# Selective-scan Mamba block with group and layer norm, then linear attention

A Trainium2 kernel in raw Bass, and a series of changes to it. Each change is traced through the code, then its result is given.

The first stage runs a setup block that loads weights and takes group-norm statistics, then a main block in which every engine walks the same `chunk_loop` over 16 token chunks. Each chunk has 128 slots, 8 inner tiles `j` by 16 states `n`; body `c` scans chunk `c`, prepares chunk `c + 1` (normalisation, input projection, convolution, SiLU) and projects chunk `c - 1`. DVE runs the recurrences into the ring `hs`, GpSimd multiplies them into the ring `hc`, and PE sums the 16 states of a tile in `y_ps`. ACT supplies the exponentials, the tanh and softplus parts and the carries. Counting semaphores such as `h_ready`, `hc_ready`, `n_summed`, `y_skip` and `xs_ready` order the engines in the main block, and the second stage runs three passes per batch in the same style.

## The inputs

The reference program's inputs, by name, type and shape:

~~~text
x: float32 [2, 512, 64, 64]
L0_conv_ln_w: float32 [512]
L0_conv_ln_b: float32 [512]
L0_conv_in_proj_w: float32 [2048, 512]
L0_conv_conv_w: float32 [1024, 4]
L0_conv_conv_b: float32 [1024]
L0_conv_x_proj_w: float32 [64, 1024]
L0_conv_dt_proj_w: float32 [1024, 32]
L0_conv_dt_proj_b: float32 [1024]
L0_conv_A_log: float32 [1024, 16]
L0_conv_D_skip: float32 [1024]
L0_conv_out_proj_w: float32 [512, 1024]
L1_conv_w_qkv: float32 [1536, 512]
L1_conv_w_out: float32 [512, 512]
L1_conv_b_out: float32 [512]
~~~

## The kernel

This version passes the check below. Parts that the changes do not touch are left out, as marked.

~~~python
import concourse.bass as bass
from concourse import mybir
from concourse.alu_op_type import AluOpType
from contextlib import ExitStack
FP32 = mybir.dt.float32
FP32R = mybir.dt.float32r
ALU = mybir.AluOpType
ACT = mybir.ActivationFunctionType
AX = mybir.AxisListType
P = 128
BATCH, DIM, TOKENS = 2, 512, 4096
CT = DIM // P
T = 512
CB = TOKENS // T
CHUNKS = BATCH * CB
INNER, STATE, TAPS, RANK = 1024, 16, 4, 32
JT = INNER // P
STEPS = JT * STATE
GROUP = DIM // 32
LN_EPS = 1e-5
GN_EPS = 1e-5
H_RING, HC_RING, DA_RING = 8, 4, 3
SUM_LAG = 2
NORM, MEAN, CENTER = (4, 5, 9, 10), (6, 7, 10, 11), 15
SQUARE, VARIANCE = (17, 20), (17, 18, 20, 21)
RSTD, NEWTON, SCALE, AFFINE = 24, 26, 27, 29
OUT_MM = (tuple(range(6, 14)), (17, *range(20, 27)), tuple(range(27, 35)), (33, *range(36, 43)))
OUT_ADD = (17, 30, 39, 47)
IN_MM = tuple(42 + 8 * t for t in range(JT))
TAP3, CONV, TANH, SILU = 6, 8, 10, 12
X_MM, DBL, DT_SPLIT = (107, 108, 109, 111), 113, 114
DT_MM, SP_ABS, SP_EXP, SP_ROUND, SP_LN, SP_REST, SP_SUM, SP_DELTA = 14, 1, 3, 4, 6, 7, 9, 10
DT_MM7, SP_ABS7, SP_EXP7, SP_ROUND7, SP_LN7, SP_REST7, SP_SUM7, SP_DELTA7 = 3, 6, 7, 8, 9, 10, 11, 12
Z_MM, Z_TANH, Z_SILU = (2, 2, 2, 3), 8, 11
Y_SKIP, Y_GATE = 3, 5
def wait(engine, sem, value):
    if isinstance(value, int) and value <= 0:
        return
    engine.wait_ge(sem, value)
def group_coefficients(nc, ctx, block, name, stats, tiles, per_tile, averages, psum, scale, bias):
    mv = ctx.enter_context(nc.sbuf_tensor(f"{name}_mean_var", [P, tiles, 2], FP32))
    gm = ctx.enter_context(nc.sbuf_tensor(f"{name}_group_mean", [P, tiles], FP32))
    dev = ctx.enter_context(nc.sbuf_tensor(f"{name}_spread", [P, tiles], FP32))
    gv = ctx.enter_context(nc.sbuf_tensor(f"{name}_group_var", [P, tiles], FP32))
    tmp = ctx.enter_context(nc.sbuf_tensor(f"{name}_tmp", [P, tiles], FP32))
    v_step = ctx.enter_context(nc.semaphore(f"{name}_v_step"))
    mean_mm = ctx.enter_context(nc.semaphore(f"{name}_mean_mm"))
    var_mm = ctx.enter_context(nc.semaphore(f"{name}_var_mm"))
    a_step = ctx.enter_context(nc.semaphore(f"{name}_a_step"))
    mean_ps, var_ps = psum[:, 0:tiles], psum[:, 64:64 + tiles]
    def vector(dve, done):
        count = [0]
        def step(instruction):
            count[0] += 1
            instruction.then_inc(v_step, 1)
            dve.wait_ge(v_step, count[0])
# ... lines 57 to 73 left out
        step(dve.tensor_tensor(scale, scale, tmp[:, :], ALU.mult))
        dve.scalar_tensor_tensor(bias, gm[:, :], -1.0, scale, ALU.mult, ALU.mult).then_inc(done, 1)
    def tensor(pe):
        pe.wait_ge(v_step, tiles)
        pe.matmul(mean_ps, averages, mv[:, :, 0], start=True, stop=True).then_inc(mean_mm, 1)
        pe.wait_ge(v_step, tiles + 4)
        pe.matmul(var_ps, averages, dev[:, :], start=True, stop=True).then_inc(var_mm, 1)
    def scalar(act):
        act.wait_ge(v_step, tiles + 5)
        act.activation(scale, gv[:, :], ACT.Ln).then_inc(a_step, 1)
        act.wait_ge(a_step, 1)
        act.activation(scale, scale, ACT.Exp, scale=-0.5).then_inc(a_step, 1)
    return vector, tensor, scalar
def mamba_and_linear_attention(nc, x, ln_w, ln_b, in_proj, conv_w, conv_b, x_proj, dt_proj, dt_b, a_log, d_skip,
                               out_proj, qkv, q_rows, w_out1, b_out1, out):
    x_v = x.rearrange("b (ct p) (cb t) -> b cb p ct t", p=P, t=T)
    x2_d = nc.dram_tensor("x2", [BATCH, DIM, TOKENS], FP32).ap()
    x2_v = x2_d.rearrange("b (ct p) (cb t) -> b cb ct p t", p=P, t=T)
    x_tile_v = x.rearrange("b (ct p) (cb t) -> b cb ct p t", p=P, t=T)
    bc_d = nc.dram_tensor("b_and_c_rows", [2 * STATE, T], FP32).ap()
    outer = ExitStack()
    with outer:
        def sb(name, shape, stack=outer, dtype=FP32):
            return stack.enter_context(nc.sbuf_tensor(name, shape, dtype))
        def sem(name):
            return outer.enter_context(nc.semaphore(name))
# ... lines 100 to 103 left out
        with layer0:
# ... lines 105 to 112 left out
            w_ln = sb("w_ln", [P, CT], layer0)
            b_ln = sb("b_ln", [P, CT], layer0)
            neg_a = sb("neg_a", [P, JT, STATE], layer0)
            channel_mean = sb("channel_mean", [P, P], layer0)
            eps = sb("eps", [P, 1], layer0)
            keep_now = sb("keep_now", [P, 2], layer0)
            units = sb("units", [P, 2], layer0)
            one, minus_one = units[:, 0:1], units[:, 1:2]
            keep = sb("keep", [P, CHUNKS + 2], layer0)
            gn_scale = sb("gn_scale", [P, BATCH * CT], layer0)
            gn_bias = sb("gn_bias", [P, BATCH * CT], layer0)
            bc = sb("bc", [P, 2, STATE, T], layer0)
            xs = sb("xs", [P, 2, JT, T], layer0)
            xn = sb("xn", [P, 2, CT, T], layer0)
            sq = sb("sq", [P, 2, T], layer0)
            raw = sb("raw", [P, T + TAPS - 1], layer0)
            zs = sb("zs", [P, T], layer0)
            halo = sb("halo", [P, JT, TAPS - 1], layer0)
            carry = sb("carry", [P, STEPS], layer0)
            sp_e = sb("sp_e", [P, T], layer0)
            sp_w = sb("sp_w", [P, T], layer0)
            sp_l = sb("sp_l", [P, T], layer0)
# ... lines 135 to 140 left out
            banks = [layer0.enter_context(nc.psum_tensor(f"bank{i}", [P, T], FP32)) for i in range(8)]
# ... lines 142 to 156 left out
            with ExitStack() as setup:
# ... lines 158 to 166 left out
                def _(sp):
                    x_rows = x.rearrange("b (ct p) l -> (b ct) p l", p=P)
                    sp.dma_start(w_in[:, :, :], in_proj.rearrange("(ct p) n -> p ct n", p=P)).then_inc(w_in_loaded, 16)
                    sp.dma_start(w_x[:, :, :], x_proj.rearrange("(j p) n -> p j n", p=P)).then_inc(weights_in, 16)
                    sp.dma_start(w_dt_raw, dt_proj).then_inc(weights_in, 16)
                    sp.dma_start(w_conv[:, :, :], conv_w).then_inc(weights_in, 16)
                    sp.dma_start(b_conv[:, :], conv_b).then_inc(weights_in, 16)
                    sp.dma_start(b_dt[:, :], dt_b).then_inc(weights_in, 16)
                    sp.dma_start(skip[:, :], d_skip).then_inc(weights_in, 16)
                    sp.dma_start(w_ln[:, :], ln_w).then_inc(weights_in, 16)
                    sp.dma_start(b_ln[:, :], ln_b).then_inc(weights_in, 16)
                    sp.dma_start(neg_a[:, :, :], a_log).then_inc(weights_in, 16)
                    for i in range(BATCH * CT):
                        wait(sp, stats_done, CB * (i - 1))
                        sp.dma_start(stage[:, i % 2, 0:TOKENS], x_rows[i]).then_inc(xin_stage[i % 2], 16)
                    sp.dma_start(w_out[:, :, :], out_proj.rearrange("(j p) n -> p j n", p=P)).then_inc(w_out_loaded, 16)
                @block.gpsimd
                def _(pool):
                    pool.memset(identity[:, :], 1.0).then_inc(consts, 1)
                    pool.memset(averages[:, :], 1.0 / GROUP).then_inc(consts, 1)
                    pool.memset(channel_mean[:, :], 1.0 / DIM).then_inc(consts, 1)
                    pool.memset(keep[:, :], 1.0).then_inc(consts, 1)
                    pool.memset(halo[:, :, :], 0.0).then_inc(consts, 1)
                    pool.memset(carry[:, :], 0.0).then_inc(consts, 1)
                    pool.memset(eps[:, :], LN_EPS).then_inc(consts, 1)
                    pool.memset(one[:, :], 1.0).then_inc(consts, 1)
                    pool.memset(minus_one[:, :], -1.0).then_inc(consts, 1)
                    pool.wait_ge(consts, 9)
                    pool.affine_select(out=identity[:, :], in_=identity[:, :], compare_op=ALU.is_equal, fill=0.0,
                                       base=0, pattern=[[-1, P]], channel_multiplier=1).then_inc(consts, 1)
                    groups = averages[:, :].rearrange("p (a g) -> p a g", g=GROUP)
                    pool.affine_select(out=groups, in_=groups, compare_op=ALU.is_ge, fill=0.0, base=0,
                                       pattern=[[-GROUP, P // GROUP], [0, GROUP]],
                                       channel_multiplier=1).then_inc(consts, 1)
                    pool.memset(keep[:, CB:CB + 1], 0.0).then_inc(consts, 1)
                    pool.wait_ge(consts, 12)
                    pool.affine_select(out=groups, in_=groups, compare_op=ALU.is_ge, fill=0.0, base=GROUP - 1,
                                       pattern=[[GROUP, P // GROUP], [0, GROUP]],
                                       channel_multiplier=-1).then_inc(consts, 1)
                    pool.wait_ge(w_in_loaded, 16)
                    pool.tensor_scalar(w_in[:, :, INNER:], w_in[:, :, INNER:], 0.5, None, ALU.mult).then_inc(halved, 1)
                    pool.wait_ge(weights_in, 16 * n_weights)
                    pool.tensor_scalar(w_conv[:, :, :], w_conv[:, :, :], 0.5, None, ALU.mult).then_inc(halved, 1)
                    pool.tensor_scalar(b_conv[:, :], b_conv[:, :], 0.5, None, ALU.mult).then_inc(halved, 1)
                    pool.tensor_copy(w_dt[:, :], w_dt_raw).then_inc(dt_high, 1)
                    pool.wait_ge(dt_high, 1)
                    low = slice(2 * RANK, 3 * RANK)
                    pool.tensor_tensor(w_dt[low, :], w_dt_raw[low, :], w_dt[low, :], ALU.subtract).then_inc(halved, 1)
                    pool.wait_ge(halved, 4)
                    pool.wait_ge(a_exp, 1)
                    pool.tensor_scalar(neg_a[:, :, :], neg_a[:, :, :], -1.0, None, ALU.mult).then_inc(halved, 1)
                @block.vector
                def _(dve):
                    for i in range(BATCH * CT):
                        dve.wait_ge(xin_stage[i % 2], 16 * (i // 2 + 1))
                        for k in range(CB):
                            dve.bn_stats(first_stats[:, i, 6 * k:6 * k + 6],
                                         stage[:, i % 2, k * T:(k + 1) * T]).then_inc(stats_done, 1)
                    dve.wait_ge(stats_done, BATCH * CT * CB)
                    gc_vector(dve, gn_done)
                @block.tensor
                def _(pe):
                    pe.wait_ge(consts, 13)
                    gc_tensor(pe)
                @block.scalar
                def _(act):
                    act.wait_ge(weights_in, 16 * n_weights)
                    act.activation(neg_a[:, :, :], neg_a[:, :, :], ACT.Exp).then_inc(a_exp, 1)
                    gc_scalar(act)
# ... lines 236 to 242 left out
            var_mm = sem("var_mm")
            rstd_guess = sem("rstd_guess")
            newton = sem("newton")
            scaled = sem("scaled")
            xn_ready = sem("xn_ready")
            in_mm = sem("in_mm")
            raw_ready = sem("raw_ready")
            tap3 = sem("tap3")
            conv_step = sem("conv_step")
            halo_saved = sem("halo_saved")
            tanh_x = sem("tanh_x")
            xs_ready = sem("xs_ready")
            x_mm = sem("x_mm")
# ... lines 256 to 270 left out
            du_ready = sem("du_ready")
            da_ready = sem("da_ready")
            dbu_ready = sem("dbu_ready")
            h_ready = sem("h_ready")
            hc_ready = sem("hc_ready")
            n_summed = sem("n_summed")
            y_skip = sem("y_skip")
            gated = sem("gated")
            out_mm = sem("out_mm")
            res_loaded = [sem(f"res_loaded{i}") for i in range(2)]
            x2_ready = sem("x2_ready")
            x2_stat = sem("x2_stat")
            x2_stored = [sem(f"x2_stored{i}") for i in range(2)]
            def settle(engine, fence):
                engine.sem_inc(fence, 1)
            def chunk_loop(body):
                def on(engine):
                    body(engine, -1, False, True, False)
                    body(engine, 0, True, True, False)
                    with engine.Fori(1, CHUNKS - 1) as c:
                        body(engine, c, True, True, True)
                    body(engine, CHUNKS - 1, True, False, True)
                    body(engine, CHUNKS, False, False, True)
                return on
            with ExitStack() as main:
                block = main.enter_context(nc.Block())
                def sync_chunk(sp, c, scan, front, project):
                    f = c + 1
                    if project:
# ... lines 300 to 312 left out
                    if front:
                        wait(sp, dbu_ready, STEPS * c + STATE + 1)
                        settle(sp, sp_fence)
                        sp.wait_ge(dbl_ready, f + 1)
# ... lines 317 to 319 left out
                        for n in range(STATE):
                            wait(sp, dbu_ready, STEPS * c + (JT - 1) * STATE + n + 1)
                            wait(sp, hc_ready, STEPS * c + (JT - 1) * STATE + n + 1)
                            for k in range(2):
                                row = STATE * k + n
                                sp.dma_start(bc[:, k, n, :],
                                             bc_d[row:row + 1, :].partition_broadcast(P)).then_inc(bc_loaded[n], 16)
                def scalar_chunk(act, c, scan, front, project):
                    f = c + 1
                    for j in range(JT):
                        for n in range(STATE):
# ... lines 331 to 355 left out
                            if front and slot == RSTD:
# ... lines 357 to 359 left out
                                act.activation(sq[:, 0, :], sq[:, 0, :], ACT.Exp,
                                               scale=-0.5).then_inc(rstd_guess, 1)
                            if front and AFFINE <= slot < AFFINE + CT:
                                ct = slot - AFFINE
# ... lines 364 to 366 left out
                                act.activation(xn[:, f % 2, ct, :], xn[:, f % 2, ct, :], ACT.Identity,
                                               scale=w_ln[:, ct:ct + 1],
                                               bias=b_ln[:, ct:ct + 1]).then_inc(xn_ready, 1)
                            for t in range(JT) if front else ():
                                if slot == IN_MM[t] + TAP3:
                                    act.wait_ge(in_mm, JT * f + t + 1)
                                    wait(act, conv_step, (TAPS - 1) * (JT * f + t))
                                    act.activation(raw[:, TAPS - 1:], in_ps[t % 2][:, :], ACT.Copy)
                                    act.activation(raw[:, 0:TAPS - 1], halo[:, t, :], ACT.Copy).then_inc(raw_ready, 1)
                                    act.wait_ge(raw_ready, JT * f + t + 1)
                                    act.activation(halo[:, t, :], in_ps[t % 2][:, T - 3:T], ACT.Copy,
                                                   scale=keep_now[:, 1:2]).then_inc(halo_saved, 1)
                                    act.wait_ge(halo_saved, JT * f + t + 1)
                                    act.activation(in_ps[t % 2][:, :], in_ps[t % 2][:, :], ACT.Identity,
                                                   scale=w_conv[:, t, TAPS - 1:TAPS],
                                                   bias=b_conv[:, t:t + 1]).then_inc(tap3, 1)
                                if slot == IN_MM[t] + TANH:
                                    act.wait_ge(conv_step, (TAPS - 1) * (JT * f + t + 1))
                                    wait(act, out_mm, CT * c)
                                    settle(act, act_fence)
                                    act.activation(xs[:, f % 2, t, :], in_ps[t % 2][:, :], ACT.Tanh).then_inc(tanh_x, 1)
                            if front and slot == DBL:
                                act.wait_ge(x_mm, f + 1)
                                wait(act, dt_mm, JT * f)
                                wait(act, bc_stored, 16 * f)
                                act.activation(bc_rows, pa[3 * RANK:, :], ACT.Copy)
                                act.activation(dt_rows[:, :], pa[0:3 * RANK, :], ACT.Copy).then_inc(dbl_ready, 1)
                            if front if j == 7 else scan:
                                nt = tile + 1
# ... lines 396 to 404 left out
                                if n == (SP_EXP7 if j == 7 else SP_EXP):
                                    act.wait_ge(sp_exp, 2 * nt + 1)
                                    act.activation(sp_e[:, :], sp_e[:, :], ACT.Exp, scale=-1.0).then_inc(sp_exp, 1)
                                    act.wait_ge(sp_exp, 2 * nt + 2)
                                    act.activation(sp_w[:, :], sp_e[:, :], ACT.Identity,
                                                   bias=one[:, 0:1]).then_inc(sp_step, 1)
                                if n == (SP_ROUND7 if j == 7 else SP_ROUND):
                                    act.wait_ge(sp_step, 2 * nt + 1)
                                    act.activation(sp_w[:, :], sp_w[:, :], ACT.Identity,
                                                   bias=minus_one[:, 0:1]).then_inc(sp_step, 1)
                                if n == (SP_LN7 if j == 7 else SP_LN):
                                    act.activation(sp_l[:, :], sp_e[:, :], ACT.Ln, bias=one[:, 0:1]).then_inc(sp_ln, 1)
                            if scan and n == Z_TANH:
                                act.wait_ge(z_mm, tile + 1)
                                wait(act, gated, tile)
                                act.activation(zs[:, :], pb[:, :], ACT.Tanh).then_inc(tanh_z, 1)
                            if scan and n > 0 or (j > 0 and scan):
                                prev = step - 1
                                col = STATE * j + n - 1
                                act.wait_ge(h_ready, prev + 1)
                                act.activation(carry[:, col:col + 1], hs[:, (n - 1) % H_RING, T - 1:T], ACT.Copy,
                                               scale=keep_now[:, 0:1]).then_inc(carried, 1)
                            if scan and j == 0 and n == 0 and not (isinstance(c, int) and c == 0):
                                act.wait_ge(h_ready, step)
                                act.activation(carry[:, STEPS - 1:STEPS], hs[:, H_RING - 1, T - 1:T], ACT.Copy,
                                               scale=keep_now[:, 0:1]).then_inc(carried, 1)
                            if (scan or front) and j == 0 and n == 0:
                                wait(act, carried, STEPS * c)
                                wait(act, halo_saved, JT * f)
                                act.activation(keep_now[:, :], keep[:, bass.ds(c + 1, 2)], ACT.Copy).then_inc(keep_set, 1)
                                act.wait_ge(keep_set, c + 2)
                            target = slot + 2
                            if scan if target < STEPS else front:
                                jn, nn = target // STATE % JT, target % STATE
                                if nn == 0:
                                    act.wait_ge(delta_ready, tile + 2)
                                wait(act, h_ready, step + (target % STEPS < DA_RING - 1))
                                act.activation(da_ps[target % STEPS % DA_RING][:, :], delta[:, jn % 2, :], ACT.Exp,
                                               scale=neg_a[:, jn, nn:nn + 1]).then_inc(da_ready, 1)
                def vector_chunk(dve, c, scan, front, project):
                    f = c + 1
                    for j in range(JT):
                        for n in range(STATE):
# ... lines 448 to 454 left out
                            if front and slot == NEWTON:
                                dve.wait_ge(rstd_guess, 2 * f + 2)
                                dve.tensor_tensor(sq[:, 1, :], sq[:, 0, :], sq[:, 0, :], ALU.mult).then_inc(newton, 1)
                                dve.wait_ge(newton, 4 * f + 1)
                                dve.scalar_tensor_tensor(sq[:, 1, :], pa[:, :], LN_EPS, sq[:, 1, :], ALU.add,
                                                         ALU.mult).then_inc(newton, 1)
                                dve.wait_ge(newton, 4 * f + 2)
                                dve.tensor_scalar(sq[:, 1, :], sq[:, 1, :], -0.5, 1.5, ALU.mult,
                                                  ALU.add).then_inc(newton, 1)
                                dve.wait_ge(newton, 4 * f + 3)
                                dve.tensor_tensor(sq[:, 0, :], sq[:, 0, :], sq[:, 1, :], ALU.mult).then_inc(newton, 1)
                            if front and slot == SCALE:
                                dve.wait_ge(newton, 4 * f + 4)
                                dve.tensor_tensor(xn[:, f % 2, :, :], xn[:, f % 2, :, :],
                                                  sq[:, 0:1, :].broadcast_to([P, CT, T]),
                                                  ALU.mult).then_inc(scaled, 1)
                            for t in range(JT) if front else ():
                                if slot == IN_MM[t] + CONV:
                                    dve.wait_ge(tap3, JT * f + t + 1)
                                    k = (TAPS - 1) * (JT * f + t)
                                    for s in range(1, TAPS):
                                        wait(dve, conv_step, k + s - 1)
                                        w = w_conv[:, t, TAPS - 1 - s:TAPS - s]
                                        dve.scalar_tensor_tensor(in_ps[t % 2][:, :], raw[:, TAPS - 1 - s:TAPS - 1 - s + T], w,
                                                                 in_ps[t % 2][:, :], ALU.mult,
                                                                 ALU.add).then_inc(conv_step, 1)
                                if slot == IN_MM[t] + SILU:
                                    dve.wait_ge(tanh_x, JT * f + t + 1)
                                    half = xs[:, f % 2, t, :]
                                    dve.scalar_tensor_tensor(half, half, 1.0, in_ps[t % 2][:, :], ALU.add,
                                                             ALU.mult).then_inc(xs_ready, 1)
                            if front and slot == DT_SPLIT:
                                dve.wait_ge(dbl_ready, f + 1)
                                mid = slice(RANK, 2 * RANK)
                                dve.tensor_tensor(dt_rows[mid, :], pa[mid, :], dt_rows[mid, :],
                                                  ALU.subtract).then_inc(dt_split, 1)
                            if scan and n == Z_SILU:
                                dve.wait_ge(tanh_z, tile + 1)
                                dve.scalar_tensor_tensor(zs[:, :], zs[:, :], 1.0, pb[:, :], ALU.add,
                                                         ALU.mult).then_inc(zs_ready, 1)
                            if n == Y_SKIP and ((scan and j > 0) or (project and j == 0)):
                                jp, o = (j - 1) % JT, (c if j > 0 else c - 1)
                                dve.wait_ge(n_summed, STATE * tile)
                                dve.scalar_tensor_tensor(xs[:, o % 2, jp, :], xs[:, o % 2, jp, :], skip[:, jp:jp + 1],
                                                         y_ps[:, :], ALU.mult, ALU.add).then_inc(y_skip, 1)
                            if project and slot in OUT_ADD:
                                ct = OUT_ADD.index(slot)
                                o = c - 1
                                dve.wait_ge(out_mm, CT * o + ct + 1)
                                dve.wait_ge(res_loaded[ct % 2], 16 * (2 * o + ct // 2 + 1))
                                dve.tensor_tensor(xres[:, ct % 2, :], out_ps[ct][:, :], xres[:, ct % 2, :],
                                                  ALU.add).then_inc(x2_ready, 1)
                                dve.wait_ge(x2_ready, CT * o + ct + 1)
                                dve.bn_stats(x2_stats[:, ct, bass.ds(o, 1), :].rearrange("p a s -> p (a s)"),
                                             xres[:, ct % 2, :]).then_inc(x2_stat, 1)
                            last = j == JT - 1 and n == STATE - 1
                            if (scan and not last) or (last and front):
                                nn, jn = (n + 1) % STATE, (j + (n + 1) // STATE) % JT
                                cn = c + 1 if last else c
                                if nn == 0:
                                    wait(dve, dbu_ready, step + 1)
                                    dve.wait_ge(delta_ready, tile + 2)
                                    wait(dve, xs_ready, JT * cn + jn + 1)
                                    dve.tensor_tensor(du_ps[:, :], delta[:, jn % 2, :], xs[:, cn % 2, jn, :],
                                                      ALU.mult).then_inc(du_ready, 1)
                                    dve.wait_ge(du_ready, tile + 2)
                                if jn == 0:
                                    dve.wait_ge(bc_loaded[nn], 32 * (cn + 1))
                                wait(dve, hc_ready, step + 2 - H_RING)
                                wait(dve, carried, step + 2 - H_RING)
                                dve.tensor_tensor(hs[:, nn % H_RING, :], du_ps[:, :], bc[:, 0, nn, :],
                                                  ALU.mult).then_inc(dbu_ready, 1)
                            if scan:
                                dve.wait_ge(da_ready, step + 1)
                                dve.wait_ge(dbu_ready, step + 1)
                                dve.tensor_tensor_scan(hs[:, n % H_RING, :], da_ps[slot % DA_RING][:, :],
                                                       hs[:, n % H_RING, :],
                                                       carry[:, STATE * j + n:STATE * j + n + 1], ALU.mult,
                                                       ALU.add).then_inc(h_ready, 1)
                def gpsimd_chunk(pool, c, scan, front, project):
                    for j in range(JT):
                        for n in range(STATE):
                            tile, slot = JT * c + j, STATE * j + n
                            step = STEPS * c + slot
                            if (front if j == 7 else scan) and n == (SP_REST7 if j == 7 else SP_REST):
                                pool.wait_ge(sp_step, 2 * tile + 4)
                                pool.tensor_tensor(sp_w[:, :], sp_w[:, :], sp_e[:, :], ALU.subtract).then_inc(sp_rest, 1)
                            nt = tile + 1
                            if (front if j == 7 else scan) and n == (SP_SUM7 if j == 7 else SP_SUM):
                                pool.wait_ge(sp_ln, nt + 1)
                                pool.tensor_tensor(sp_m[:, :], sp_m[:, :], sp_l[:, :], ALU.add).then_inc(sp_sum, 1)
                            if (front if j == 7 else scan) and n == (SP_DELTA7 if j == 7 else SP_DELTA):
                                pool.wait_ge(sp_sum, nt + 1)
                                pool.wait_ge(sp_rest, nt + 1)
                                wait(pool, da_ready, STATE * (nt - 1))
                                wait(pool, du_ready, nt - 1)
                                pool.tensor_tensor(delta[:, (j + 1) % 2, :], sp_m[:, :], sp_w[:, :],
                                                   ALU.subtract).then_inc(delta_ready, 1)
                            if n == Y_GATE and ((scan and j > 0) or (project and j == 0)):
                                jp, o = (j - 1) % JT, (c if j > 0 else c - 1)
                                pool.wait_ge(y_skip, tile)
                                pool.wait_ge(zs_ready, tile)
                                pool.tensor_tensor(xs[:, o % 2, jp, :], xs[:, o % 2, jp, :], zs[:, :],
                                                   ALU.mult).then_inc(gated, 1)
                            if scan:
                                pool.wait_ge(h_ready, step + 1)
                                wait(pool, n_summed, step + 1 - HC_RING)
                                pool.tensor_tensor(hc[:, n % HC_RING, :], hs[:, n % H_RING, :], bc[:, 1, n, :],
                                                   ALU.mult).then_inc(hc_ready, 1)
                def tensor_chunk(pe, c, scan, front, project):
                    f = c + 1
                    for j in range(JT):
                        for n in range(STATE):
                            tile, slot = JT * c + j, STATE * j + n
                            step = STEPS * c + slot
                            if front and slot in MEAN:
# ... lines 571 to 576 left out
                                if ct == CT - 1:
                                    mm.then_inc(mean_mm, 1)
                            if front and slot in VARIANCE:
                                ct = VARIANCE.index(slot)
# ... lines 581 to 583 left out
                            for t in range(JT) if front else ():
# ... lines 585 to 587 left out
                                if ct == 0 and t < 2:
                                    pe.wait_ge(xn_ready, CT * (f + 1))
                                    wait(pe, x2_ready, CT * (c - 1) + 3 + t)
                                    if not project:
                                        pe.wait_ge(newton, 4 * f + 2)
                                elif ct == 0:
                                    pe.wait_ge(xs_ready, JT * f + t - 1)
                                mm = pe.matmul(in_ps[t % 2][:, :], w_in[:, ct, t * P:(t + 1) * P], xn[:, f % 2, ct, :],
                                               start=ct == 0, stop=ct == CT - 1)
                                if ct == CT - 1:
                                    mm.then_inc(in_mm, 1)
                            if front and slot in X_MM:
                                k = X_MM.index(slot)
                                if k == 0:
                                    pe.wait_ge(xs_ready, JT * (f + 1) - 1)
                                for t in (2 * k, 2 * k + 1):
                                    pe.wait_ge(xs_ready, JT * f + t + 1)
                                    mm = pe.matmul(pa[:, :], w_x[:, t, :], xs[:, f % 2, t, :], start=t == 0,
                                                   stop=t == JT - 1)
                                if k == 3:
                                    mm.then_inc(x_mm, 1)
                            if n == DT_MM and (scan and j < 6 or front and j == 7):
                                wait(pe, zs_ready, tile + 1 if scan else 0)
                                jd = (j + 2) % JT
                                pe.matmul(pb[:, :], w_dt[:, jd * P:(jd + 1) * P], dt_rows[:, :], start=True,
                                          stop=True).then_inc(dt_mm, 1)
                            if front and j == 7 and n == DT_MM7:
                                pe.wait_ge(dt_split, f + 1)
                                pe.wait_ge(xs_ready, JT * (f + 1))
                                pe.matmul(pout[:, :], w_dt[:, 0:P], dt_rows[:, :], start=True,
                                          stop=True).then_inc(dt_mm, 1)
                            for ct in range(CT) if scan else ():
                                if n != Z_MM[ct]:
                                    continue
                                if ct == 0:
                                    pe.wait_ge(dt_read, tile + 1 + (j < 7))
                                    wait(pe, zs_ready, tile)
                                lo = INNER + j * P
                                mm = pe.matmul(pb[:, :], w_in[:, ct, lo:lo + P], xn[:, c % 2, ct, :], start=ct == 0,
                                               stop=ct == CT - 1)
                                if ct == CT - 1:
                                    mm.then_inc(z_mm, 1)
                            for ct in range(CT) if project else ():
                                if slot not in OUT_MM[ct]:
# ... lines 632 to 643 left out
                                if k == JT - 1:
                                    mm.then_inc(out_mm, 1)
                            if (scan and slot >= SUM_LAG) or (project and slot < SUM_LAG):
                                js, ns = (slot - SUM_LAG) // STATE % JT, (slot - SUM_LAG) % STATE
                                pe.wait_ge(hc_ready, step - SUM_LAG + 1)
                                if ns == 0:
                                    wait(pe, y_skip, tile)
                                pe.matmul(y_ps[:, :], identity[:, :], hc[:, ns % HC_RING, :], start=ns == 0,
                                          stop=ns == STATE - 1).then_inc(n_summed, 1)
                @block.sync
                def _(sp):
                    for i in range(2):
                        sp.sem_inc(x2_stored[i], 16)
                    chunk_loop(sync_chunk)(sp)
                    for i in range(2):
                        sp.wait_ge(x2_stored[i], 16 * (CHUNKS * CT // 2 + 1))
                @block.scalar
                def _(act):
                    chunk_loop(scalar_chunk)(act)
                @block.vector
                def _(dve):
                    chunk_loop(vector_chunk)(dve)
                @block.gpsimd
                def _(pool):
                    chunk_loop(gpsimd_chunk)(pool)
                @block.tensor
                def _(pe):
                    pe.wait_ge(w_out_loaded, 16)
                    chunk_loop(tensor_chunk)(pe)
        layer1 = ExitStack()
        with layer1:
# ... lines 675 to 695 left out
            banks = [layer1.enter_context(nc.psum_tensor(f"l1_bank{i}", [P, T], FP32)) for i in range(8)]
# ... lines 697 to 715 left out
            PAIRS = CB // 2
            KEYS, VALUES, OUTPUT = range(3)
            out_v = out.rearrange("b (ct p) (cb t) -> b cb p ct t", p=P, t=T)
            def pass_loop(pair, b, number):
                def on(engine):
                    pair(engine, b, number, 0)
                    with engine.Fori(1, PAIRS - 1) as i:
                        pair(engine, b, number, i)
                    pair(engine, b, number, PAIRS - 1)
                return on
            def y_out(u):
                return keys[:, :, u * T:(u + 1) * T]
            def products(pe, out, left, right):
                pairs = ((0, 0), (0, 1), (1, 0))
                for ct in range(CT):
                    for number, (l, r) in enumerate(pairs):
                        last = ct == CT - 1 and number == len(pairs) - 1
                        mm = pe.matmul(out, left(l, ct), right(r, ct), start=ct == 0 and number == 0, stop=last)
                return mm
            with ExitStack() as stack:
# ... lines 736 to 741 left out
                def _(sp):
                    def load(b, cb, u):
                        sp.dma_start(xl[:, u, :, :], x2_d[b].rearrange("(ct p) (cb t) -> cb p ct t", p=P, t=T)[cb]
                                     ).then_inc(loaded[u], 16)
                    load(0, 0, 0)
                    sp.dma_start(ek[:, 0, :, :], qkv[:, DIM:2 * DIM].rearrange("(ct p) n -> p ct n", p=P)
                                 ).then_inc(w1_loaded, 16)
                    def load_rest():
                        sp.dma_start(ek[:, 1, :, :], qkv[:, 2 * DIM:].rearrange("(ct p) n -> p ct n", p=P)
                                     ).then_inc(w1_rest_loaded, 16)
                        sp.dma_start(w_q[:, :, :], q_rows.rearrange("(m p) n -> p m n", p=P)
                                     ).then_inc(w1_rest_loaded, 16)
                        sp.dma_start(w_o[:, :, :], w_out1.rearrange("(m p) n -> p m n", p=P)
                                     ).then_inc(w1_rest_loaded, 16)
                        sp.dma_start(b_o[:, :], b_out1).then_inc(w1_rest_loaded, 16)
                    def pair(sp, b, number, i):
                        for u in range(2):
                            a, q = CB * b + 2 * i + u, 3 * CB * b + CB * number + 2 * i + u
                            same = not (isinstance(i, int) and i == PAIRS - 1 and u == 1)
                            nb, ncb = (b, 2 * i + u + 1) if same else (b + (number == OUTPUT), 0)
                            if nb < BATCH:
                                wait(sp, normed, CT * q)
                                if number == OUTPUT and not (isinstance(i, int) and i == 0 and u == 0):
                                    settle(sp, sp1_fence)
                                    sp.wait_ge(y_ready, CT * a)
                                settle(sp, sp1_fence)
                                load(nb, ncb, 1 - u)
                            if number == OUTPUT:
                                sp.wait_ge(y_ready, CT * (a + 1))
                                settle(sp, sp1_fence)
                                sp.dma_start(out_v[b, 2 * i + u], y_out(u)).then_inc(stored[u], 16)
                        if b == 0 and number == KEYS and isinstance(i, int) and i == 0:
                            load_rest()
                    for b in range(BATCH):
                        for number in (KEYS, VALUES, OUTPUT):
                            pass_loop(pair, b, number)(sp)
                    for u in range(2):
                        sp.wait_ge(stored[u], 16 * BATCH * PAIRS)
                @block.gpsimd
                def _(pool):
                    pool.memset(context[:, :, :], 0.0).then_inc(zeroed, 1)
                    def pair(pool, b, number, i):
                        for u in range(2):
                            q = 3 * CB * b + CB * number + 2 * i + u
                            for ct in range(CT):
                                pool.wait_ge(normed, CT * q + ct + 1)
                                pool.tensor_tensor(xg_parts[1][:, u, ct, :], xg[:, ct % 2, :],
                                                   xg_parts[0][:, u, ct, :], ALU.subtract).then_inc(lowered, 1)
                        if b == 0 and number == KEYS and isinstance(i, int) and i == 0:
                            pool.wait_ge(w1_rest_loaded, 64)
                            pool.tensor_copy(w_v[0][:, :, :], ek[:, 1, :, :]).then_inc(v_split, 1)
                            pool.wait_ge(v_split, 1)
                            pool.tensor_tensor(w_v[1][:, :, :], ek[:, 1, :, :], w_v[0][:, :, :],
                                               ALU.subtract).then_inc(v_split, 1)
                    for b in range(BATCH):
                        for number in (KEYS, VALUES, OUTPUT):
                            pass_loop(pair, b, number)(pool)
                @block.scalar
                def _(act):
# ... lines 801 to 817 left out
                    act.wait_ge(w1_loaded, 16)
                    act.activation(w_k[0][:, :, :], ek[:, 0, :, :], ACT.Copy).then_inc(k_high, 1)
                    act.wait_ge(gn1_done, 1)
                    act.wait_ge(loaded[0], 16)
# ... lines 822 to 994 left out
def kernel(**inputs):
# ... lines 996 to 999 left out
    def rows(v, k):
        v = _np.asarray(v)
        return _np.ascontiguousarray(_np.moveaxis(v.reshape((k, 128) + v.shape[1:]), 0, 1))
# ... lines 1003 to 1023 left out
    for name, a in laid.items():
        a = _np.ascontiguousarray(a)
        arrays[f"in_{name}"] = a
        args.append(nc.dram_tensor(f"in_{name}", a.shape, _mybir.dt.from_np(a.dtype), kind="ExternalInput").ap())
    args.append(nc.dram_tensor("out_0", (2, 512, 4096), _mybir.dt.float32, kind="ExternalOutput").ap())
# ... lines 1029 to 1032 left out
~~~

## The check

Each version is built for the chip and then run in the instruction-level simulator with its race detector on. The run must end, and the outputs must be finite and agree with the reference within bounds. A version can fail by a data race (a PSUM bank conflict among them), a semaphore race, a deadlock, NaN or inf, wrong values, a read of memory that it has not written, or a refusal by the build. The simulator fills memory that was never written with NaN and refuses most reads of bytes that still belong to an earlier tile.

## Change 1, to the kernel above

~~~diff
--- before.py
+++ after.py
@@ -116,8 +116,8 @@
             channel_mean = sb("channel_mean", [P, P], layer0)
             eps = sb("eps", [P, 1], layer0)
             keep_now = sb("keep_now", [P, 2], layer0)
-            units = sb("units", [P, 2], layer0)
-            one, minus_one = units[:, 0:1], units[:, 1:2]
+            one = sb("one", [P, 1], layer0)
+            minus_one = sb("minus_one", [P, 1], layer0)
             keep = sb("keep", [P, CHUNKS + 2], layer0)
             gn_scale = sb("gn_scale", [P, BATCH * CT], layer0)
             gn_bias = sb("gn_bias", [P, BATCH * CT], layer0)
@@ -125,7 +125,7 @@
             xs = sb("xs", [P, 2, JT, T], layer0)
             xn = sb("xn", [P, 2, CT, T], layer0)
             sq = sb("sq", [P, 2, T], layer0)
-            raw = sb("raw", [P, T + TAPS - 1], layer0)
+            acc = sb("acc", [P, T], layer0)
             zs = sb("zs", [P, T], layer0)
             halo = sb("halo", [P, JT, TAPS - 1], layer0)
             carry = sb("carry", [P, STEPS], layer0)
@@ -246,7 +246,6 @@
             scaled = sem("scaled")
             xn_ready = sem("xn_ready")
             in_mm = sem("in_mm")
-            raw_ready = sem("raw_ready")
             tap3 = sem("tap3")
             conv_step = sem("conv_step")
             halo_saved = sem("halo_saved")
@@ -370,21 +369,17 @@
                             for t in range(JT) if front else ():
                                 if slot == IN_MM[t] + TAP3:
                                     act.wait_ge(in_mm, JT * f + t + 1)
-                                    wait(act, conv_step, (TAPS - 1) * (JT * f + t))
-                                    act.activation(raw[:, TAPS - 1:], in_ps[t % 2][:, :], ACT.Copy)
-                                    act.activation(raw[:, 0:TAPS - 1], halo[:, t, :], ACT.Copy).then_inc(raw_ready, 1)
-                                    act.wait_ge(raw_ready, JT * f + t + 1)
-                                    act.activation(halo[:, t, :], in_ps[t % 2][:, T - 3:T], ACT.Copy,
-                                                   scale=keep_now[:, 1:2]).then_inc(halo_saved, 1)
-                                    act.wait_ge(halo_saved, JT * f + t + 1)
-                                    act.activation(in_ps[t % 2][:, :], in_ps[t % 2][:, :], ACT.Identity,
+                                    wait(act, xs_ready, JT * f + t)
+                                    act.activation(acc[:, :], in_ps[t % 2][:, :], ACT.Identity,
                                                    scale=w_conv[:, t, TAPS - 1:TAPS],
                                                    bias=b_conv[:, t:t + 1]).then_inc(tap3, 1)
                                 if slot == IN_MM[t] + TANH:
-                                    act.wait_ge(conv_step, (TAPS - 1) * (JT * f + t + 1))
+                                    act.wait_ge(conv_step, 6 * (JT * f + t + 1))
+                                    act.activation(halo[:, t, :], in_ps[t % 2][:, T - 3:T], ACT.Copy,
+                                                   scale=keep_now[:, 1:2]).then_inc(halo_saved, 1)
                                     wait(act, out_mm, CT * c)
                                     settle(act, act_fence)
-                                    act.activation(xs[:, f % 2, t, :], in_ps[t % 2][:, :], ACT.Tanh).then_inc(tanh_x, 1)
+                                    act.activation(xs[:, f % 2, t, :], acc[:, :], ACT.Tanh).then_inc(tanh_x, 1)
                             if front and slot == DBL:
                                 act.wait_ge(x_mm, f + 1)
                                 wait(act, dt_mm, JT * f)
@@ -471,17 +466,20 @@
                             for t in range(JT) if front else ():
                                 if slot == IN_MM[t] + CONV:
                                     dve.wait_ge(tap3, JT * f + t + 1)
-                                    k = (TAPS - 1) * (JT * f + t)
+                                    wait(dve, halo_saved, JT * (f - 1) + t + 1)
+                                    k = 6 * (JT * f + t)
                                     for s in range(1, TAPS):
-                                        wait(dve, conv_step, k + s - 1)
+                                        wait(dve, conv_step, k + 2 * (s - 1))
                                         w = w_conv[:, t, TAPS - 1 - s:TAPS - s]
-                                        dve.scalar_tensor_tensor(in_ps[t % 2][:, :], raw[:, TAPS - 1 - s:TAPS - 1 - s + T], w,
-                                                                 in_ps[t % 2][:, :], ALU.mult,
+                                        dve.scalar_tensor_tensor(acc[:, s:T], in_ps[t % 2][:, 0:T - s], w, acc[:, s:T], ALU.mult,
+                                                                 ALU.add).then_inc(conv_step, 1)
+                                        dve.scalar_tensor_tensor(acc[:, 0:s], halo[:, t, TAPS - 1 - s:TAPS - 1], w,
+                                                                 acc[:, 0:s], ALU.mult,
                                                                  ALU.add).then_inc(conv_step, 1)
                                 if slot == IN_MM[t] + SILU:
                                     dve.wait_ge(tanh_x, JT * f + t + 1)
                                     half = xs[:, f % 2, t, :]
-                                    dve.scalar_tensor_tensor(half, half, 1.0, in_ps[t % 2][:, :], ALU.add,
+                                    dve.scalar_tensor_tensor(half, half, 1.0, acc[:, :], ALU.add,
                                                              ALU.mult).then_inc(xs_ready, 1)
                             if front and slot == DT_SPLIT:
                                 dve.wait_ge(dbl_ready, f + 1)
@@ -613,7 +611,7 @@
                                           stop=True).then_inc(dt_mm, 1)
                             if front and j == 7 and n == DT_MM7:
                                 pe.wait_ge(dt_split, f + 1)
-                                pe.wait_ge(xs_ready, JT * (f + 1))
+                                pe.wait_ge(halo_saved, JT * (f + 1))
                                 pe.matmul(pout[:, :], w_dt[:, 0:P], dt_rows[:, :], start=True,
                                           stop=True).then_inc(dt_mm, 1)
                             for ct in range(CT) if scan else ():
~~~

The change drops `raw` and accumulates the convolution in a single SBUF buffer `acc`, reading taps straight from `in_ps` and `halo`, and gives `one` and `minus_one` their own tensors. Two things are to be checked: whether each `halo[:, t, :]` is read by the taps before its overwrite, and whether `in_ps[t % 2]` and `acc` are reused only after their last readers.

At `CONV` DVE waits for `halo_saved` at `JT * (f - 1) + t + 1`, the save of this tile one chunk earlier. It then issues two instructions for each `s` of 1, 2, 3: six `conv_step` increments a tile, on disjoint columns of `acc` within one `s`, with `wait(dve, conv_step, k + 2 * (s - 1))` between one `s` and the next. ACT awaits `conv_step` at `6 * (JT * f + t + 1)` before it overwrites `halo[:, t, :]`, so every read is over.

The last reader of `acc` for tile t - 1 is the SiLU multiply, which raises `xs_ready` to `JT * f + t`; ACT awaits that value before the next write of `acc`. In `in_ps` the taps finish before the halo copy, and that copy precedes `Tanh` on ScalarE's queue, strict FIFO by the Trainium skill's PSUM page. `tanh_x` gates the multiply, and PE awaits `xs_ready` for tile t - 2.

Tiles 0 and 1 follow the previous chunk's `X_MM` waits for all eight tiles. Those waits, ending at slot 111, also precede `DT_MM7` at slot 115, so its new wait loses no order.

Verdict: it passes the check.

Result: the version passed the check.

## Change 2, on top of change 1

~~~diff
--- before.py
+++ after.py
@@ -589,7 +589,7 @@
                                     if not project:
                                         pe.wait_ge(newton, 4 * f + 2)
                                 elif ct == 0:
-                                    pe.wait_ge(xs_ready, JT * f + t - 1)
+                                    pe.wait_ge(halo_saved, JT * f + t - 1)
                                 mm = pe.matmul(in_ps[t % 2][:, :], w_in[:, ct, t * P:(t + 1) * P], xn[:, f % 2, ct, :],
                                                start=ct == 0, stop=ct == CT - 1)
                                 if ct == CT - 1:
@@ -597,7 +597,7 @@
                             if front and slot in X_MM:
                                 k = X_MM.index(slot)
                                 if k == 0:
-                                    pe.wait_ge(xs_ready, JT * (f + 1) - 1)
+                                    pe.wait_ge(halo_saved, JT * (f + 1) - 1)
                                 for t in (2 * k, 2 * k + 1):
                                     pe.wait_ge(xs_ready, JT * f + t + 1)
                                     mm = pe.matmul(pa[:, :], w_x[:, t, :], xs[:, f % 2, t, :], start=t == 0,
~~~

The change makes two waits in `tensor_chunk`, before the matmuls into `in_ps` and the first into `pa`, watch `halo_saved` instead of `xs_ready`. Two things are to be checked: whether `halo_saved` at `JT * f + t - 1` follows every read of the reused `in_ps` bank, and whether the `X_MM` matmuls still wait for every `xs` tile they read.

In the version it starts from, three steps read a tile's `in_ps` bank. The ACT tap into `acc` raises `tap3`; the DVE taps await `tap3` and raise `conv_step` six times; the ACT copy into `halo[:, t, :]` awaits all six and itself raises `halo_saved`. `Tanh` and the SiLU multiply read only `acc` and `xs`. One save is counted per tile, so `JT * f + t - 1` means that the saves of tiles 0 to t - 2 of this chunk have completed; for `f` 0 and `t` 2 the value is 1, the save of tile 0. The matmul therefore follows every read of the bank it reuses. Tiles 0 and 1 take the other branch, after the previous chunk's `X_MM` waits on PE.

At `k == 0`, slot 107, PE now awaits `JT * (f + 1) - 1` saves, through tile 6, whose copy ACT issues at slot 100. Each save follows the last `in_ps` read of its tile, so every `in_ps` read that the old wait put ahead of the first `X_MM` matmul is still ahead of it. Below it `pe.wait_ge(xs_ready, JT * f + t + 1)` is unchanged and runs for both tiles of each `k`, counting 8f + 1 up to 8f + 8. Each matmul into `pa` still finds its `xs` tile finished.

Verdict: it passes the check.

Result: the version passed the check.

## Change 3, to the kernel above

~~~diff
--- before.py
+++ after.py
@@ -21,6 +21,7 @@
 GN_EPS = 1e-5
 H_RING, HC_RING, DA_RING = 8, 4, 3
 SUM_LAG = 2
+BLOCKS = T // P
 NORM, MEAN, CENTER = (4, 5, 9, 10), (6, 7, 10, 11), 15
 SQUARE, VARIANCE = (17, 20), (17, 18, 20, 21)
 RSTD, NEWTON, SCALE, AFFINE = 24, 26, 27, 29
@@ -32,7 +33,7 @@
 DT_MM, SP_ABS, SP_EXP, SP_ROUND, SP_LN, SP_REST, SP_SUM, SP_DELTA = 14, 1, 3, 4, 6, 7, 9, 10
 DT_MM7, SP_ABS7, SP_EXP7, SP_ROUND7, SP_LN7, SP_REST7, SP_SUM7, SP_DELTA7 = 3, 6, 7, 8, 9, 10, 11, 12
 Z_MM, Z_TANH, Z_SILU = (2, 2, 2, 3), 8, 11
-Y_SKIP, Y_GATE = 3, 5
+Y_COPY, Y_SKIP, Y_GATE = 2, 4, 6
 def wait(engine, sem, value):
     if isinstance(value, int) and value <= 0:
         return
@@ -274,6 +275,8 @@
             h_ready = sem("h_ready")
             hc_ready = sem("hc_ready")
             n_summed = sem("n_summed")
+            y_copied = sem("y_copied")
+            y_back = sem("y_back")
             y_skip = sem("y_skip")
             gated = sem("gated")
             out_mm = sem("out_mm")
@@ -413,7 +416,12 @@
                                     act.activation(sp_w[:, :], sp_w[:, :], ACT.Identity,
                                                    bias=minus_one[:, 0:1]).then_inc(sp_step, 1)
                                 if n == (SP_LN7 if j == 7 else SP_LN):
+                                    wait(act, y_back, tile)
                                     act.activation(sp_l[:, :], sp_e[:, :], ACT.Ln, bias=one[:, 0:1]).then_inc(sp_ln, 1)
+                            if n == Y_COPY and ((scan and j > 0) or (project and j == 0)):
+                                act.wait_ge(n_summed, STATE * tile)
+                                act.wait_ge(sp_sum, tile)
+                                act.activation(sp_l[:, :], y_ps[:, :], ACT.Copy).then_inc(y_copied, 1)
                             if scan and n == Z_TANH:
                                 act.wait_ge(z_mm, tile + 1)
                                 wait(act, gated, tile)
@@ -494,7 +502,7 @@
                                                          ALU.mult).then_inc(zs_ready, 1)
                             if n == Y_SKIP and ((scan and j > 0) or (project and j == 0)):
                                 jp, o = (j - 1) % JT, (c if j > 0 else c - 1)
-                                dve.wait_ge(n_summed, STATE * tile)
+                                dve.wait_ge(y_back, tile)
                                 dve.scalar_tensor_tensor(xs[:, o % 2, jp, :], xs[:, o % 2, jp, :], skip[:, jp:jp + 1],
                                                          y_ps[:, :], ALU.mult, ALU.add).then_inc(y_skip, 1)
                             if project and slot in OUT_ADD:
@@ -648,8 +656,20 @@
                                 pe.wait_ge(hc_ready, step - SUM_LAG + 1)
                                 if ns == 0:
                                     wait(pe, y_skip, tile)
-                                pe.matmul(y_ps[:, :], identity[:, :], hc[:, ns % HC_RING, :], start=ns == 0,
-                                          stop=ns == STATE - 1).then_inc(n_summed, 1)
+                                for q in range(BLOCKS):
+                                    mm = pe.matmul(y_ps[:, q * P:(q + 1) * P],
+                                                   hc[:, ns % HC_RING, q * P:(q + 1) * P], identity[:, :],
+                                                   start=ns == 0 and q == 0, stop=ns == STATE - 1,
+                                                   is_transpose=True, skip_group_check=True)
+                                mm.then_inc(n_summed, 1)
+                                if ns == STATE - 1:
+                                    pe.wait_ge(y_copied, tile)
+                                    for q in range(BLOCKS):
+                                        mm = pe.matmul(y_ps[:, q * P:(q + 1) * P],
+                                                       sp_l[:, q * P:(q + 1) * P], identity[:, :],
+                                                       start=q == 0, stop=True, is_transpose=True,
+                                                       skip_group_check=True)
+                                    mm.then_inc(y_back, 1)
                 @block.sync
                 def _(sp):
                     for i in range(2):
~~~

The change sums `hc` transposed in `y_ps`, copies the sum to `sp_l`, and transposes it back into `y_ps` before `Y_SKIP`. Two things are to be checked: whether the `is_transpose` matmuls accumulate over `STATE` in all column blocks with only one `start`, and whether `SUM_LAG` ordering through `sp_sum`, `y_copied` and `y_back` keeps both uses of `sp_l` apart without a deadlock.

Each `ns` writes four transposed `hc` blocks into their own 128 columns of `y_ps`, with `start` only at `ns` 0, `q` 0. The Trainium skill's PSUM page says a start clears the bits of the whole 2 KiB bank, so blocks 1 to 3 overwrite at `ns` 0 and all add for `ns` 1 to 15. That page says of 1- and 2-byte transposes that they never add, and the printed lines define just `FP32` and `FP32R`. The return pass writes each block once and undoes the transpose.

For `tile` 1, PE reaches `n_summed` 16 at slot 17. That needs `hc_ready` 16, and GpSimd issued the product of slot 15 after its `sp_sum` wait at slot 10, so the old logarithm has been read when ACT copies at slot 18. The copy raises `y_copied` to 1, PE raises `y_back` to 1, and DVE at slot 20 and ACT's logarithm at slot 22 await that 1.

Up to the copy at slot 18 ACT's carries need `h_ready` 17; DVE through slot 19 needs `hc_ready` no higher than 13. Neither needs PE past slot 17, so no circle forms. Seven copies in chunk 0, then one at `j` 0, keep both counts equal to `tile`.

Verdict: it passes the check.

Result: the version passed the check.
